# A change to a kernel

A Trainium2 kernel in raw Bass. Each change is traced through the code before it is run; then its result is given, and at the end why.

## The inputs

The reference program's inputs, by name, type and shape:

~~~text
x: float32 [16, 128, 256]
ctx_512: float32 [16, 128, 128]
itok_BxS2xS_0_7: int32 [16, 128, 128]
L0_attn_Wq: float32 [256, 256]
L0_attn_bq: float32 [256]
L0_attn_Wk: float32 [256, 256]
L0_attn_bk: float32 [256]
L0_attn_Wv: float32 [256, 256]
L0_attn_bv: float32 [256]
L0_attn_Wo: float32 [256, 256]
L0_attn_bo: float32 [256]
L0_xattn_proj_in: float32 [8, 512, 256]
L0_xattn_proj_out: float32 [8, 256, 512]
L0_ffn_weight: float32 [256, 256]
~~~

## The kernel

This version passes the check below. Parts that the changes do not touch are left out, as marked.

~~~python
from contextlib import ExitStack
import concourse.bass as bass
from concourse import mybir
ALU = mybir.AluOpType
ACT = mybir.ActivationFunctionType
AX_X = mybir.AxisListType.X
F32 = mybir.dt.float32
BF16 = mybir.dt.bfloat16
F16 = mybir.dt.float16
I32 = mybir.dt.int32
P = 128
BATCH, SEQ, D = 16, 128, 256
HEADS = 16
DH = D // HEADS
TOPK = 32
EXPERTS, HIDDEN = 8, 512
CD = D // P
CH = HIDDEN // P
UB = 2
UT = UB * SEQ
UNITS = BATCH // UB
HG = P // DH
GROUPS = HEADS // HG
TILES = UB * GROUPS
QB = P // HG
BLOCKS = SEQ // QB
FREE_BLOCKS = TOPK // QB
HALF = BLOCKS // 2
STRIP = 32
STRIPS = [slice(i, i + STRIP) for i in range(0, P, STRIP)]
SH = STRIP // DH
VW = DH + 1
SCALE = DH ** -0.5
EPS = 1e-5
MASKED = -1e30
TAKEN = -3e38
ROUND = 1.5 * 2.0 ** 23
QPOS, QNEG = 7, 8
RING_STEPS = 2 * EXPERTS
STAGED = 2
EXPONENT = 1 << 23
def keys(j):
    return QB * (j + 1)
def pitch(half):
    return QB * (HALF * (half + 1) - 1)
def score_at(j):
    half, i = divmod(j, HALF)
    return (HI_FROM if half else 0) + pitch(half) * i
def prob_at(j):
    return 64 * j if j < HALF else 64 * HALF + P * (j - HALF)
P_COLS = prob_at(BLOCKS)
SEL_FROM = prob_at(FREE_BLOCKS)
HI_FROM = pitch(0) * (HALF - 1) + keys(HALF - 1)
S_COLS = HI_FROM + pitch(1) * (HALF - 1) + keys(BLOCKS - 1)
LO_FROM = 512 - HI_FROM
ROUNDS = TOPK // 8
STAGES = 2 * ROUNDS - 1
SEL_GROUP = (BLOCKS - FREE_BLOCKS) // 2
SEL_STEPS = 2 * STAGES
def expert_steps():
    steps = [("L1", 0, 0), ("L1", 0, 1)]
    for e in range(1, EXPERTS):
        steps += [("L1", e, 0), ("L2", e - 1, 0), ("L1", e, 1), ("L2", e - 1, 1)]
    return steps + [("L2", EXPERTS - 1, 0), ("L2", EXPERTS - 1, 1)]
SLOTS = 4 * EXPERTS
STEADY = {
# ... lines 67 to 77 left out
FIRST = STEADY | {
# ... lines 79 to 87 left out
SECOND = STEADY | {
# ... lines 89 to 96 left out
LAST = STEADY | {
# ... lines 98 to 105 left out
PREP_SLOTS = 6.0
PREP = {
# ... lines 108 to 110 left out
TILE_STEPS = (("pe", "scores"), ("act", "copy_scores"), ("act", "exp"), ("dve", "keep"), ("pe", "attend"),
              ("dve", "normalise"))
UNIT_STEPS = (
# ... lines 114 to 122 left out
PREP_STEPS = (("sp", "load_w"), ("act", "w_squares"), ("pe", "w_sum"), ("dve", "w_scale"), ("act", "w_high"),
              ("pool", "w1_low"), ("pool", "w2_low"))
def build_schedule():
    placed = []
    def put(slot, engine, name, v, *args):
        placed.append((slot, (engine, name, v, args)))
    for v in range(UNITS):
        at = FIRST if v == 0 else SECOND if v == 1 else LAST if v == UNITS - 1 else STEADY
        base = SLOTS * v
        for i, (kind, e, z) in enumerate(expert_steps()):
            s = base + at["experts"] + i
            put(s, "pe", kind, v, e, z)
            if kind == "L1":
                put(s + at["relu"], "act", "relu", v, e, z)
                put(s + at["h_low"], "pool", "h_low", v, e, z)
            elif z == 1:
                put(s + at["gate_out"], "act", "gate_out", v, e)
                put(s + at["gated_add"], "pool", "gated_add", v, e)
        for k in range(TILES):
            tile = base + SLOTS // TILES * k + at[f"shift{k}"]
            put(tile, "dve", "first_max", v, k)
            for r in range(STAGES):
                put(tile + at["select"] + r // 2 * at["pace"], "dve", "select", v, k, r)
            for engine, name in TILE_STEPS:
                put(tile + at[name], engine, name, v, k)
            for half, n in enumerate(("", "2")):
                put(tile + at["turn_probs" + n], "pe", "turn_probs", v, k, half)
                put(tile + at["copy_probs" + n], "act", "copy_probs", v, k, half)
            put(base + at["spread_q"] + k, "pool", "spread_q", v, k)
        for b in range(UB):
            put(base + at["gate_sums"] + b, "dve", "gate_sums", v, b)
        for engine, name in UNIT_STEPS:
            put(base + at[name], engine, name, v)
    for e in range(EXPERTS):
        for engine, name in PREP_STEPS:
# ... lines 158 to 161 left out
    for engine, name in (("act", "ffn_abs"), ("pe", "ffn_sum"), ("dve", "ffn_ternary")):
        put(PREP[name], engine, name, 0)
    return [step for _, step in sorted(placed, key=lambda x: x[0])]
SCHEDULE = build_schedule()
def decoder_layer(nc, x, xt, ctx_w, itok, wqt, bq, wkt, bk, wvt, bv, wot, bo, w1t, w2t, ffnt,
                  c_ident, c_hadamard, c_causal, c_heads, out):
    with ExitStack() as stack:
        def sb(name, shape, dt=F32):
            return stack.enter_context(nc.sbuf_tensor(name, shape, dt))
        def sem(name):
            return stack.enter_context(nc.semaphore(name))
        def bank(name):
            return stack.enter_context(nc.psum_tensor(name, [P, 512], F32))
# ... lines 175 to 193 left out
        ident_h = sb("ident_h", [P, P], BF16)
        causal = sb("causal", [P, HALF * QB])
        causal_h = sb("causal_h", [P, HALF * QB], BF16)
        head_mask = sb("head_mask", [P, SH])
        ones = sb("ones", [P, P])
        minus_half = sb("minus_half", [P, UB])
        xt_sb = sb("xt_sb", [P, CD, UT])
        qt_sb = sb("qt_sb", [P, GROUPS, UT])
        kt_sb = sb("kt_sb", [P, GROUPS, UT])
        q_spread = sb("q_spread", [P, TILES, BLOCKS, SH, QB])
        v_sb = sb("v_sb", [P, UB * HEADS, VW])
        s_sb = sb("s_sb", [P, 2, S_COLS])
# ... lines 206 to 209 left out
        p_sb = sb("p_sb", [P, 2, P_COLS])
        pt_sb = sb("pt_sb", [P, 2, HG, BLOCKS, QB])
        rsum = sb("rsum", [P, HG])
        o_sb = sb("o_sb", [P, UB, D])
# ... lines 214 to 245 left out
        ps_s = stack.enter_context(nc.psum_tensor("ps_s", [P, 1024], F32))
        ps_e = ps_s[:, 1024 - (P_COLS - SEL_FROM):1024]
        ps_pt, ps_misc = bank("ps_pt"), bank("ps_misc")
        ps_z = [bank("ps_z0"), bank("ps_z1")]
# ... lines 250 to 284 left out
        MISC = {
# ... lines 286 to 292 left out
        def walk(engine, step, eng):
            for e, name, v, args in SCHEDULE:
                if e == engine:
                    step(name, v, *args)
        def wait(eng, s, value):
            if value > 0:
                eng.wait_ge(s, value)
# ... lines 300 to 302 left out
            def rows(a):
                return a.rearrange("(c p) n -> p c n", p=P)
            def load_xt(v):
                for read in (q_ready, k_ready, v_ready):
                    wait(sp, read, v)
                sp.dma_start(xt_sb[:, :, :], rows(xt)[:, :, v * UT:(v + 1) * UT]).then_inc(s_xt, 16)
# ... lines 309 to 346 left out
        CONSTS = 5 * 16
        @block.gpsimd
        def _(pool):
            nc.gpsimd.memset(minus_half[:, :], -0.5)
            nc.gpsimd.memset(ones[:, :], 1.0)
            nc.gpsimd.memset(v_sb[:, :, DH:VW], 1.0)
            nc.gpsimd.memset(pt_sb[:, :, :, :, :], 0.0).then_inc(pool_const, 1)
            pool.wait_ge(s_const, CONSTS)
            def step(name, v, *args):
                if name == "spread_q":
# ... lines 357 to 361 left out
                    nc.gpsimd.tensor_tensor(
                        q_spread[:, k, :, :, :], q_in.broadcast_to([P, BLOCKS, SH, QB]),
                        head_mask[:, :].rearrange("p (a h c) -> p a h c", a=1, c=1).broadcast_to([P, BLOCKS, SH, QB]),
                        ALU.mult).then_inc(spread_ready, 1)
                elif name == "x_plus_bo":
# ... lines 367 to 390 left out
                    nc.gpsimd.tensor_tensor(lo[:, e, :, :], raw[:, e % STAGED, :, :], hi[:, e, :, :],
                                            ALU.subtract).then_inc(ready, 1)
                elif name == "gated_add":
                    e, = args
                    pool.wait_ge(go_done, EXPERTS * v + e + 1)
                    prev = x1 if e == 0 else acc
                    wait(pool, acc_done, EXPERTS * v + e)
                    if e == 0:
                        wait(pool, x2_ready, v)
                    nc.gpsimd.tensor_tensor(acc[:, :, :], go_sb[:, e % 2, :, :], prev[:, :, :], ALU.add)\
                        .then_inc(acc_done, 1)
                elif name == "ffn_residual":
                    pool.wait_ge(f_scaled, v + 1)
                    wait(pool, out_ready, v)
                    nc.gpsimd.tensor_tensor(t3[:, :, :], f_sb[:, :, :], x2[:, :, :], ALU.add).then_inc(t3_ready, 1)
                elif name in ("rstd1", "rstd2", "rstd3"):
                    i = int(name[-1]) - 1
                    pool.wait_ge(stat_step[i], 2 * (v + 1))
                    pool.sem_inc(pool_held, 1)
                    nc.gpsimd.tensor_scalar(var_eps[:, i, :], meanvar[:, i, :, 1], EPS, None, ALU.add)\
                        .then_inc(eps_added[i], 1)
                    pool.wait_ge(eps_added[i], v + 1)
                    nc.gpsimd.tensor_tensor(rstd[:, i, :], var_eps[:, i, :], minus_half[:, :], ALU.pow)\
                        .then_inc(rstd_ready[i], 1)
            walk("pool", step, pool)
        @block.scalar
        def _(act):
            act.wait_ge(s_const, CONSTS)
            act.activation(ident_h[:, :], ident[:, :], ACT.Copy)
            act.activation(causal_h[:, :], causal[:, :], ACT.Copy).then_inc(cast_done, 1)
            def step(name, v, *args):
                n = TILES * v + args[0] if name in ("exp", "copy_scores", "copy_probs") else None
                if name == "copy_q" or name == "copy_k":
                    ready, dst, bias, copied = ((q_ready, qt_sb, bq_sb, q_copied) if name == "copy_q"
                                                else (k_ready, kt_sb, bk_sb, k_copied))
                    act.wait_ge(ready, v + 1)
                    if name == "copy_q":
                        wait(act, spread_ready, TILES * v)
                    else:
                        wait(act, s_ready, TILES * v)
                    for g in range(GROUPS):
                        last = act.activation(dst[:, g, :], ps_misc[:, g * UT:(g + 1) * UT], ACT.Identity,
                                              bias=bias[:, g:g + 1])
                    last.then_inc(copied, 1)
                elif name == "copy_v":
                    act.wait_ge(v_ready, v + 1)
                    wait(act, pv_ready, TILES * v)
                    act.activation(v_sb[:, :, 0:DH], ps_misc[:, :].rearrange("p (h d) -> p h d", d=DH), ACT.Copy)\
                        .then_inc(v_copied, 1)
                elif name == "copy_scores":
                    k, = args
                    wait(act, p_ready, n - 1)
                    act.wait_ge(s_ready, n + 1)
                    act.activation(s_sb[:, k % 2, :], ps_s[:, LO_FROM:LO_FROM + S_COLS], ACT.Copy).then_inc(s_copied, 1)
                elif name == "exp":
                    k, = args
                    act.wait_ge(max_ready, n + 1)
                    act.sem_inc(act_held, 1)
                    act.activation(neg_max[:, k % 2, :], top8[:, k % 2, :, 0], ACT.Copy, scale=-SCALE)\
                        .then_inc(nmax_ready, 1)
                    act.wait_ge(nmax_ready, n + 1)
                    wait(act, pt_ready, 2 * n - 2)
                    if n < TILES * UNITS - 1:
                        act.wait_ge(s_copied, n + 2)
                    for j in range(BLOCKS):
                        m, at = QB * (j + 1), prob_at(j)
                        dst = p_sb[:, k % 2, at:at + m] if j < FREE_BLOCKS else ps_e[:, at - SEL_FROM:at - SEL_FROM + m]
                        last = act.activation(dst, s_sb[:, k % 2, score_at(j):score_at(j) + m], ACT.Exp,
                                              bias=neg_max[:, k % 2, j:j + 1], scale=SCALE)
                    last.then_inc(e_ready, 1)
                elif name == "copy_probs":
                    k, half = args
                    rows = P if half else P // 2
                    act.wait_ge(pt_ready, 2 * n + half + 1)
                    wait(act, pv_ready, n - 1)
                    act.activation(
                        pt_sb[0:rows, k % 2, :, HALF * half:HALF * (half + 1), :].rearrange("p h j q -> p j h q"),
                        ps_pt[0:rows, :].rearrange("p (j h q) -> p j h q", h=HG, q=QB), ACT.Copy)\
                        .then_inc(pt_copied, 1)
                elif name == "copy_ot":
                    act.wait_ge(ot_ready, v + 1)
                    if v == 0:
                        act.wait_ge(s_vo, 64)
                    for c in range(CD):
                        last = act.activation(ot_sb[:, c, :], ps_misc[:, c * UT:(c + 1) * UT], ACT.Identity,
                                              bias=bv_sb[:, c:c + 1])
                    last.then_inc(ot_copied, 1)
                elif name in ("x1t_high", "x2t_high"):
                    ready, dst, done = ((x1t_ready, x1t_hi, x1t_high) if name == "x1t_high"
                                        else (x2t_ready, x2t_hi, x2t_high))
                    act.wait_ge(ready, v + 1)
                    act.activation(dst[:, :, :], ps_misc[:, :].rearrange("p (c t) -> p c t", c=CD), ACT.Copy)\
                        .then_inc(done, 1)
                elif name == "relu":
                    e, z = args
                    i = RING_STEPS * v + 2 * e + z
                    act.wait_ge(l1_done, i + 1)
                    wait(act, l2_done, RING_STEPS * v + 2 * e - 2)
                    act.activation(h_hi[:, e % 2, 2 * z:2 * z + 2, :],
                                   ps_z[z][:, :].rearrange("p (c t) -> p c t", c=2), ACT.Relu)\
                        .then_inc(relu_done, 1)
                    wait(act, h_low_done, i - 1)
                    act.activation(h_raw[:, z, :, :],
                                   ps_z[z][:, :].rearrange("p (c t) -> p c t", c=2), ACT.Relu)\
                        .then_inc(relu_done, 1)
                elif name == "gate_out":
                    e, = args
                    act.wait_ge(l2_done, RING_STEPS * v + 2 * e + 2)
                    if e == 0:
                        act.wait_ge(gate_ready, v + 1)
                    wait(act, acc_done, EXPERTS * v + e - 1)
                    for b in range(UB):
                        last = act.activation(go_sb[:, e % 2, b, :], ps_o[e % 2][:, b * D:(b + 1) * D], ACT.Copy,
                                              scale=gate[:, b, e:e + 1])
                    last.then_inc(go_done, 1)
                elif name == "ffn_abs":
                    act.wait_ge(s_ffnw, 32)
                    act.activation(tmp_a[:, :, :], ffn_sb[:, :, :], ACT.Abs).then_inc(ffn_abs, 1)
                    act.activation(had_h[:, :, :], had_sb[:, :, :], ACT.Copy).then_inc(had_cast, 1)
                elif name == "w_squares":
                    e, = args
                    act.wait_ge(w_loaded[e % STAGED], 32 * (e // STAGED + 1))
                    act.activation(w1_hi[:, e, :, :], w1_raw[:, e % STAGED, :, :], ACT.Square,
                                   accum_out=w_sq[:, e, 0:1])
                    act.activation(w2_hi[:, e, :, :], w2_raw[:, e % STAGED, :, :], ACT.Square,
                                   accum_out=w_sq[:, e, 1:2]).then_inc(w_squared, 1)
                elif name == "w_high":
                    e, = args
                    act.wait_ge(w_step, 3 * (e + 1))
                    act.activation(w1_hi[:, e, :, :], w1_raw[:, e % STAGED, :, :], ACT.Copy,
                                   scale=w_pow[:, e, 0:1]).then_inc(w_high_ready, 1)
                    act.activation(w2_hi[:, e, :, :], w2_raw[:, e % STAGED, :, :], ACT.Copy,
                                   scale=w_pow[:, e, 1:2]).then_inc(w_high_ready, 1)
                elif name == "to_q4":
                    act.wait_ge(quant_step, 4 * (v + 1))
                    act.activation(q4[:, :, :], clipped[:, :, :], ACT.Copy, bias=-ROUND).then_inc(q4_ready, 1)
                elif name == "copy_q4t":
                    act.wait_ge(q4t_ready, v + 1)
                    act.activation(q4t[:, :, :], misc_h[:, 0:CD * UT].rearrange("p (c t) -> p c t", c=CD), ACT.Copy)\
                        .then_inc(q4t_copied, 1)
            walk("act", step, act)
        @block.tensor
        def _(pe):
            misc_before = [None]
            def take_misc(name, v, k=0):
                if misc_before[0] is not None:
                    s, per_unit, count, v0, k0 = misc_before[0]
                    pe.wait_ge(s, v0 * per_unit + count(k0))
                misc_before[0] = (*MISC[name], v, k)
            def project(w, ready):
                for g in range(GROUPS):
                    for c in range(CD):
                        last = pe.matmul(ps_misc[:, g * UT:(g + 1) * UT], w[:, c, g * P:(g + 1) * P],
                                         xt_sb[:, c, :], start=c == 0, stop=c == CD - 1)
                last.then_inc(ready, 1)
            def rows_by(lhs_parts, rhs, ready):
                terms = [(lhs, c) for c in range(CD) for lhs in lhs_parts]
                for b in range(UB):
                    for n, (lhs, c) in enumerate(terms):
                        last = pe.matmul(ps_misc[:, b * D:(b + 1) * D], lhs[:, c, b * SEQ:(b + 1) * SEQ],
                                         rhs[:, c, :], start=n == 0, stop=n == len(terms) - 1)
                last.then_inc(ready, 1)
            def turn(src, idn, ready, dst):
                for c in range(CD):
                    for b in range(UB):
                        last = pe.transpose(dst[:, c * UT + b * SEQ:c * UT + (b + 1) * SEQ],
                                            src[:, b, c * P:(c + 1) * P], idn[:, :])
                last.then_inc(ready, 1)
            def step(name, v, *args):
                if name in MISC:
                    take_misc(name, v, *args)
                if name == "q":
                    pe.wait_ge(s_xt, 16 * (v + 1))
                    project(wq_sb, q_ready)
                elif name == "k":
                    pe.wait_ge(s_xt, 16 * (v + 1))
                    project(wk_sb, k_ready)
                elif name == "v":
                    pe.wait_ge(s_xt, 16 * (v + 1))
                    if v == 0:
                        pe.wait_ge(s_vo, 64)
                    rows_by([xt_sb], wv_sb, v_ready)
                elif name == "ffn_sum":
                    pe.wait_ge(pool_const, 1)
                    pe.wait_ge(ffn_abs, 1)
                    for c in range(CD):
                        last = pe.matmul(ps_o[1][:, 0:D], ones[:, :], tmp_a[:, c, :], start=c == 0, stop=c == CD - 1)
                    last.then_inc(ffn_sum, 1)
                elif name == "scores":
                    k, = args
                    n = TILES * v + k
                    b, g = divmod(k, GROUPS)
                    if n == 0:
                        pe.wait_ge(cast_done, 1)
                    pe.wait_ge(spread_ready, n + 1)
                    pe.wait_ge(k_copied, v + 1)
                    wait(pe, p_ready, n - 1)
                    wait(pe, s_copied, n)
                    wait(pe, s_zeroed, 1)
                    pe.sem_inc(pe_held, 1)
                    for half in range(2):
                        for i in range(HALF):
                            j = HALF * half + i
                            to = LO_FROM + score_at(j)
                            for at in STRIPS:
                                pe.matmul(ps_s[at, to:to + keys(j)],
                                          q_spread[at, k, j, :, :].rearrange("p h q -> p (h q)"),
                                          kt_sb[at, g, b * SEQ:b * SEQ + keys(j)], start=i == 0, stop=True,
                                          skip_group_check=True)
                    for half in range(2):
                        to, step_by = LO_FROM + score_at(HALF * half) + keys(HALF * half), pitch(half) + QB
                        for at in STRIPS:
                            own = ps_s[at, to - step_by:to + (HALF - 1) * step_by].rearrange("p (i c) -> p i c", i=HALF)
                            last = pe.matmul(own[:, :, step_by - QB:step_by], ident_h[at, at],
                                             causal_h[at, :].rearrange("p (i c) -> p i c", i=HALF),
                                             start=False, stop=True, skip_group_check=True)
                    last.then_inc(s_ready, 1)
                elif name == "turn_probs":
                    k, half = args
                    n = TILES * v + k
                    pe.wait_ge(p_ready, n + 1)
                    wait(pe, pt_copied, 2 * n + half)
                    for i in range(HALF):
                        at = prob_at(HALF * half + i)
                        last = pe.transpose(ps_pt[:, i * P:(i + 1) * P], p_sb[:, k % 2, at:at + P], ident[:, :])
                    last.then_inc(pt_ready, 1)
                elif name == "attend":
                    k, = args
                    n = TILES * v + k
                    b, g = divmod(k, GROUPS)
                    pe.wait_ge(pt_copied, 2 * n + 2)
                    pe.wait_ge(v_copied, v + 1)
                    for h in range(HG):
                        for half in range(2):
                            rows = slice(HALF * QB * half, HALF * QB * (half + 1))
                            last = pe.matmul(ps_misc[rows, h * VW:(h + 1) * VW],
                                             pt_sb[:, k % 2, h, HALF * half:HALF * (half + 1), :]
                                             .rearrange("p j q -> p (j q)"),
                                             v_sb[:, b * HEADS + g * HG + h, :], start=True, stop=True)
                    last.then_inc(pv_ready, 1)
                elif name == "turn_o":
                    pe.wait_ge(o_ready, TILES * (v + 1))
                    turn(o_sb, ident, ot_ready, ps_misc)
                elif name == "out_proj":
                    pe.wait_ge(ot_copied, v + 1)
                    rows_by([ot_sb], wo_sb, y_ready)
                elif name == "turn_x1":
                    pe.wait_ge(x1_ready, v + 1)
                    turn(x1, ident, x1t_ready, ps_misc)
                elif name == "L1":
                    e, z = args
                    i = RING_STEPS * v + 2 * e + z
                    if e == 0 and z == 0:
                        pe.wait_ge(x1t_low, v + 1)
                    if v == 0:
                        pe.wait_ge(w1_low_ready, e + 1)
                    wait(pe, relu_done, 2 * i - 2)
                    for d in range(2):
                        at = (2 * z + d) * P
                        terms = [(w, x, c) for c in range(CD) for w, x in ((w1_lo, x1t_hi), (w1_hi, x1t_lo),
                                                                           (w1_hi, x1t_hi))]
                        for n, (w, x, c) in enumerate(terms):
                            last = pe.matmul(ps_z[z][:, d * UT:(d + 1) * UT], w[:, e, c, at:at + P], x[:, c, :],
                                             start=n == 0, stop=n == len(terms) - 1)
                    last.then_inc(l1_done, 1)
                elif name == "L2":
                    e, b = args
                    i = RING_STEPS * v + 2 * e + b
                    if v == 0:
                        pe.wait_ge(w2_low_ready, e + 1)
                    pe.wait_ge(h_low_done, RING_STEPS * v + 2 * e + 2)
                    wait(pe, go_done, EXPERTS * v + e - 1)
                    if v == 0 and e == 0:
                        pe.wait_ge(w_step, 3 * EXPERTS - 2)
                        pe.wait_ge(ffn_prep, 1)
                    terms = [(h, w, c) for c in range(CH) for h, w in ((h_lo, w2_hi), (h_hi, w2_lo), (h_hi, w2_hi))]
                    for n, (h, w, c) in enumerate(terms):
                        last = pe.matmul(ps_o[e % 2][:, b * D:(b + 1) * D],
                                         h[:, e % 2, c, b * SEQ:(b + 1) * SEQ], w[:, e, c, :],
                                         start=n == 0, stop=n == len(terms) - 1)
                    last.then_inc(l2_done, 1)
                elif name == "w_sum":
                    e, = args
                    if e == 0:
                        pe.wait_ge(pool_const, 1)
                    pe.wait_ge(w_squared, e + 1)
                    wait(pe, w_step, 3 * e - 2)
                    pe.matmul(ps_o[0][:, 0:2], ones[:, :], w_sq[:, e, :], start=True, stop=True)\
                        .then_inc(w_summed, 1)
                elif name == "turn_x2":
                    pe.wait_ge(x2_ready, v + 1)
                    turn(x2, ident, x2t_ready, ps_misc)
                elif name == "hadamard":
                    pe.wait_ge(x2t_low, v + 1)
                    pe.wait_ge(had_cast, 1)
                    rows_by([x2t_lo, x2t_hi], had_h, xh_ready)
                elif name == "turn_q4":
                    pe.wait_ge(q4_ready, v + 1)
                    turn(q4, ident_h, q4t_ready, misc_h)
                elif name == "ffn":
                    pe.wait_ge(q4t_copied, v + 1)
                    pe.wait_ge(ffn_prep, 3)
                    rows_by([q4t], tern_sb, f_ready)
            pe.wait_ge(s_qk, 32)
            walk("pe", step, pe)
        @block.vector
        def _(dve):
            V = nc.vector
            def layernorm_stats(i, src, v):
                for b in range(UB):
                    last = V.bn_stats(stats[:, i, b, :], src[:, b, :])
                last.then_inc(stat_step[i], 1)
                dve.wait_ge(stat_step[i], 2 * v + 1)
                dve.sem_inc(dve_held, 1)
                for b in range(UB):
                    last = V.bn_aggr(meanvar[:, i, b, :], stats[:, i, b, :])
                last.then_inc(stat_step[i], 1)
            def layernorm_apply(i, dst, src, v, ready):
                dve.wait_ge(rstd_ready[i], v + 1)
                dve.sem_inc(dve_held, 1)
                for b in range(UB):
                    last = V.tensor_scalar(dst[:, b, :], src[:, b, :], meanvar[:, i, b, 0:1], rstd[:, i, b:b + 1],
                                           ALU.subtract, ALU.mult)
                last.then_inc(ready, 1)
            def step(name, v, *args):
                if name == "first_max":
                    k, = args
                    n = TILES * v + k
                    dve.wait_ge(s_copied, n + 1)
                    wait(dve, e_ready, n - 1)
                    dve.sem_inc(dve_held, 1)
                    for j in range(BLOCKS):
                        last = V.max(top8[:, k % 2, j, :],
                                     s_sb[:, k % 2, score_at(j):score_at(j) + QB * (j + 1)])
                    last.then_inc(max_ready, 1)
                elif name == "select":
                    k, r = args
                    n = TILES * v + k
                    if r == 0:
                        dve.wait_ge(max_ready, n + 1)
                        wait(dve, p_ready, n)
                    for i, j in enumerate(range(FREE_BLOCKS, BLOCKS)):
                        m = QB * (j + 1)
                        t = taken[:, prob_at(j):prob_at(j) + m]
                        if r > 0 and i % SEL_GROUP == 0:
                            dve.wait_ge(sel_step, SEL_STEPS * n + 2 * (r - 1) + i // SEL_GROUP + 1)
                        if i % SEL_GROUP == 0:
                            dve.sem_inc(dve_held, 1)
                        if r % 2 == 1:
                            last = V.max(next8[:, j, :], t)
                        elif r == 0:
                            last = V.match_replace(t, top8[:, k % 2, j, :],
                                                   s_sb[:, k % 2, score_at(j):score_at(j) + m], TAKEN)
                        else:
                            last = V.match_replace(t, next8[:, j, :], t, TAKEN)
                        if i % SEL_GROUP == SEL_GROUP - 1:
                            last.then_inc(sel_step, 1)
                elif name == "keep":
                    k, = args
                    n = TILES * v + k
                    dve.wait_ge(e_ready, n + 1)
                    dve.wait_ge(sel_step, SEL_STEPS * (n + 1))
                    wait(dve, pt_ready, 2 * n - 2)
                    V.scalar_tensor_tensor(p_sb[:, k % 2, SEL_FROM:P_COLS], taken[:, SEL_FROM:P_COLS], TAKEN, ps_e,
                                           ALU.is_equal, ALU.mult).then_inc(p_ready, 1)
                elif name == "normalise":
                    k, = args
                    n = TILES * v + k
                    b, g = divmod(k, GROUPS)
                    dve.wait_ge(pv_ready, n + 1)
                    wait(dve, ot_ready, v)
                    pv = ps_misc[:, 0:HG * VW].rearrange("p (h c) -> p h c", c=VW)
                    V.reciprocal(rsum[:, :], pv[:, :, DH]).then_inc(rsum_ready, 1)
                    dve.wait_ge(rsum_ready, n + 1)
                    V.tensor_tensor(o_sb[:, b, g * P:(g + 1) * P].rearrange("p (h c) -> p h c", c=DH),
                                    pv[:, :, 0:DH],
                                    rsum[:, :].rearrange("p (h a) -> p h a", a=1).broadcast_to([P, HG, DH]),
                                    ALU.mult).then_inc(o_ready, 1)
                elif name == "ln1_stats":
                    dve.wait_ge(y_ready, v + 1)
                    dve.wait_ge(xb_ready, v + 1)
                    wait(dve, x1_ready, v)
                    V.tensor_tensor(t1[:, :, :], ps_misc[:, :].rearrange("p (b n) -> p b n", b=UB),
                                    xb_sb[:, :, :], ALU.add).then_inc(t1_ready, 1)
                    dve.wait_ge(t1_ready, v + 1)
                    layernorm_stats(0, t1, v)
                elif name == "ln1_apply":
                    wait(dve, x1t_ready, v)
                    wait(dve, acc_done, EXPERTS * (v - 1) + 1)
                    layernorm_apply(0, x1, t1, v, x1_ready)
                elif name == "gate_sums":
                    b, = args
                    dve.wait_ge(s_ctx, 32 * (v + 1))
                    for e in range(EXPERTS):
                        last = V.scalar_tensor_tensor(gate_part[:, b, e, :], itok_sb[:, b, :], float(e),
                                                      ctx_sb[:, b, :], ALU.is_equal, ALU.mult,
                                                      accum_out=gate_raw[:, b, e:e + 1])
                    last.then_inc(gate_summed, 1)
                elif name == "gate_scale":
                    dve.wait_ge(gate_summed, UB * (v + 1))
                    dve.wait_ge(w_undo_step, 2)
                    wait(dve, go_done, EXPERTS * v)
                    undo = w_undo[:, :].rearrange("p (b e) -> p b e", b=1).broadcast_to([P, UB, EXPERTS])
                    V.tensor_tensor(gate[:, :, :], gate_raw[:, :, :], undo, ALU.mult).then_inc(gate_ready, 1)
                elif name in ("x1t_low", "x2t_low"):
                    high, hi, lo, done = ((x1t_high, x1t_hi, x1t_lo, x1t_low) if name == "x1t_low"
                                          else (x2t_high, x2t_hi, x2t_lo, x2t_low))
                    dve.wait_ge(high, v + 1)
                    V.tensor_tensor(lo[:, :, :], ps_misc[:, :].rearrange("p (c t) -> p c t", c=CD), hi[:, :, :],
                                    ALU.subtract).then_inc(done, 1)
                elif name == "ffn_ternary":
                    dve.wait_ge(ffn_sum, 1)
                    V.tensor_scalar(wscale[:, :], ps_o[1][:, 0:D], 1.0 / D, 1e-5, ALU.mult, ALU.max)\
                        .then_inc(ffn_prep, 1)
                    dve.wait_ge(ffn_prep, 1)
                    for c in range(CD):
                        V.scalar_tensor_tensor(tmp_a[:, c, :], wscale[:, :], 0.5, ffn_sb[:, c, :], ALU.mult,
                                               ALU.is_lt)
                        last = V.scalar_tensor_tensor(tmp_b[:, c, :], wscale[:, :], -0.5, ffn_sb[:, c, :], ALU.mult,
                                                      ALU.is_gt)
                    last.then_inc(ffn_prep, 1)
                    dve.wait_ge(ffn_prep, 2)
                    V.tensor_tensor(tern_sb[:, :, :], tmp_a[:, :, :], tmp_b[:, :, :], ALU.subtract)\
                        .then_inc(ffn_prep, 1)
                elif name == "w_scale":
                    e, = args
                    dve.wait_ge(w_summed, e + 1)
                    V.tensor_scalar(w_ms[:, e, :], ps_o[0][:, 0:2], 1.0 / (HIDDEN * D), 1e-36, ALU.mult, ALU.max)\
                        .then_inc(w_step, 1)
                    dve.wait_ge(w_step, 3 * e + 1)
                    V.tensor_scalar(w_half[:, e, :], w_ms[:, e, :].bitcast(I32), 24, None, ALU.logical_shift_right)\
                        .then_inc(w_step, 1)
                    dve.wait_ge(w_step, 3 * e + 2)
                    V.tensor_scalar(w_pow[:, e, :].bitcast(I32), w_half[:, e, :], -float(EXPONENT),
                                    190.0 * EXPONENT, ALU.mult, ALU.add).then_inc(w_step, 1)
                    if e == EXPERTS - 1:
                        dve.wait_ge(w_step, 3 * EXPERTS)
# ... lines 828 to 867 left out
                elif name == "ln3_apply":
                    dve.wait_ge(s_store, 16 * (v + 1))
                    layernorm_apply(2, out_sb, t3, v, out_ready)
            V.memset(ps_s[:, :], 0.0).then_inc(s_zeroed, 1)
            for b in (taken, p_sb):
                last = V.memset(b[:], 0.0)
# ... lines 874 to 876 left out
_INPUTS = ["x", "xt", "ctx_w", "itok", "wqt", "bq", "wkt", "bk", "wvt", "bv", "wot", "bo", "w1t", "w2t", "ffnt",
           "c_ident", "c_hadamard", "c_causal", "c_heads"]
def kernel(x, ctx_512, itok_BxS2xS_0_7, L0_attn_Wq, L0_attn_bq, L0_attn_Wk, L0_attn_bk, L0_attn_Wv, L0_attn_bv,
# ... lines 880 to 887 left out
    def by_chunk(bias):
        return np.asarray(bias).reshape(CD, P).T
    row, col = np.arange(P)[:, None], np.arange(P)[None, :]
    arrays = {
# ... lines 892 to 901 left out
        "c_causal": np.tile(np.where(col[:, :QB] > row % QB, MASKED, 0.0), (1, HALF)).astype(np.float32),
        "c_heads": (row // DH % SH == col[:, :SH]).astype(np.float32),
    }
    arrays = {f"in_{n}": np.ascontiguousarray(arrays[n]) for n in _INPUTS}
    nc = bacc.Bacc("TRN2", target_bir_lowering=False, num_devices=1)
    args = [nc.dram_tensor(n, a.shape, mb.dt.from_np(a.dtype), kind="ExternalInput").ap() for n, a in arrays.items()]
    out = nc.dram_tensor("out", (BATCH, SEQ, D), mb.dt.float32, kind="ExternalOutput").ap()
# ... lines 909 to 912 left out
~~~

## The check

Each version is built for the chip and then run in the instruction-level simulator with its race detector on. The run must end, and the outputs must be finite and agree with the reference within bounds. A version can fail by a data race, a semaphore race, a deadlock, NaN or inf, wrong values, a read of memory that it has not written, or a refusal by the build. The simulator fills memory that was never written with NaN and refuses most reads of bytes that still belong to an earlier tile. The race detector takes semaphore waits and drains, with what follows from them, as order. Queue order serves between TensorE's matmuls and transposes, except in the row-tile case below; on another engine it does not order a compute instruction's write after an earlier compute instruction's read, whatever the distance. It also counts as data races, when nothing orders them, two engines on one PSUM bank and 32-partition quadrant, reads included; two matmuls from different row tiles of one tiling mode into one bank and quadrant; and two Pool instructions in which different Q7 cores both read or both write the same 16 partitions, the cores being counted from each operand's start partition. A wait on an engine's compute instruction covers its earlier compute instructions. Most reads of SBUF or PSUM bytes last written under another tensor's name are refused, padding included.

## Change 1, to the kernel above

~~~diff
--- before.py
+++ after.py
@@ -588,19 +588,20 @@
                     wait(pe, s_copied, n)
                     wait(pe, s_zeroed, 1)
                     pe.sem_inc(pe_held, 1)
-                    for half in range(2):
-                        for i in range(HALF):
+                    for i in range(HALF):
+                        for half in range(2):
                             j = HALF * half + i
                             to = LO_FROM + score_at(j)
-                            for at in STRIPS:
-                                pe.matmul(ps_s[at, to:to + keys(j)],
+                            for s, at in enumerate(STRIPS):
+                                pe.matmul(ps_s[STRIPS[s ^ half], to:to + keys(j)],
                                           q_spread[at, k, j, :, :].rearrange("p h q -> p (h q)"),
                                           kt_sb[at, g, b * SEQ:b * SEQ + keys(j)], start=i == 0, stop=True,
                                           skip_group_check=True)
                     for half in range(2):
                         to, step_by = LO_FROM + score_at(HALF * half) + keys(HALF * half), pitch(half) + QB
-                        for at in STRIPS:
-                            own = ps_s[at, to - step_by:to + (HALF - 1) * step_by].rearrange("p (i c) -> p i c", i=HALF)
+                        for s, at in enumerate(STRIPS):
+                            own = ps_s[STRIPS[s ^ half], to - step_by:to + (HALF - 1) * step_by]\
+                                .rearrange("p (i c) -> p i c", i=HALF)
                             last = pe.matmul(own[:, :, step_by - QB:step_by], ident_h[at, at],
                                              causal_h[at, :].rearrange("p (i c) -> p i c", i=HALF),
                                              start=False, stop=True, skip_group_check=True)
@@ -624,7 +625,7 @@
                         for half in range(2):
                             rows = slice(HALF * QB * half, HALF * QB * (half + 1))
                             last = pe.matmul(ps_misc[rows, h * VW:(h + 1) * VW],
-                                             pt_sb[:, k % 2, h, HALF * half:HALF * (half + 1), :]
+                                             pt_sb[:, k % 2, h ^ SH * half, HALF * half:HALF * (half + 1), :]
                                              .rearrange("p j q -> p (j q)"),
                                              v_sb[:, b * HEADS + g * HG + h, :], start=True, stop=True)
                     last.then_inc(pv_ready, 1)
~~~

### Trace

1. The diff, hunk by hunk.
 - Scores loop: the order becomes `for i` outside, `for half` inside. The output strip becomes `STRIPS[s ^ half]`; the operands stay at strip `at`. Buffers: ps_s, q_spread, kt_sb. `start=i == 0` is kept.
 - Causal loop: the output strip of `own` becomes `STRIPS[s ^ half]`; ident_h and causal_h stay at `at`.
 - Attend: the head index of pt_sb becomes `h ^ SH * half`. ps_misc and v_sb indices stay.
 - No semaphore, wait, pool or shape changes.

2. Constants. DH=16, HG=8, GROUPS=2, TILES=4, QB=16, BLOCKS=8, FREE_BLOCKS=2, HALF=4, SH=2. pitch(0)=48 and pitch(1)=112. HI_FROM = 144+64 = 208, LO_FROM = 304, S_COLS = 208+336+128 = 672. Half 0 occupies ps_s columns 304..511, all in its first bank. Half 1 occupies 512..975, all in its second bank.

3. Which tiles write where. For half 0, row strip s writes column strip s in the first bank. For half 1, row strips 0,1,2,3 write column strips 1,0,3,2 in the second bank. Could two row tiles meet in one bank and quadrant? Bank 0 quadrant q sees only row tile q, and bank 1 quadrant q sees only row tile q^1. The causal matmuls use the same pairing: half 1, s=0 reads ident_h[0:32, 0:32] and writes quadrant 1 of bank 1, as the scores did with row tile 0. Tile n+1 repeats the pairing. No printed transpose or other matmul targets ps_s. The forbidden row-tile conflict therefore does not arise, and queue order holds between the score and its causal addition, since both come from the same row tile.

4. Is an off-diagonal array tile legal? The Trainium skill's TensorE page takes the row position from the start of lhsT and rhs in SBUF and the column position from the output start in PSUM, and states that row and column tiling compose as (32i, 32j). Here both inputs start at 32s, and the output starts at 32(s^half) with 32 partitions. lhsT has 2*16 = 32 columns, so M=32 matches. Positions such as (96,64) are of the allowed form. In the causal case bf16 meets bf16, as before.

5. Written bits under the new order. Trip i=0, half 0: columns 304..319, `start` true, clears bank 0 in quadrant s. Trip i=0, half 1: j=4, columns 512..591, `start` true, clears bank 1 in quadrant s^1. Trip i=1: j=1 to 352..383, then j=5 to 624..719, no start. Trip i=2: j=2 to 400..447, then j=6 to 736..847. Last trip i=3: j=3 to 448..511, then j=7 to 848..975. Does a start clear a group still needed? Each bank and quadrant receives exactly one start, as its first write, because the interleaved halves sit in different banks. Ranges within a bank are disjoint, so later blocks find clear bits and overwrite whatever stale exp data ps_e left.

6. Causal addresses. Half 0: to=320, step_by=64, view 256..511, last 16 of each 64 are 304..319, 368..383, 432..447, 496..511, the diagonal parts of j=0..3. Half 1: to=592, step_by=128, view 464..975, with touched chunks 576..591, 704..719, 832..847, 960..975. Bits are set there in the same quadrants by step 5, so these add. Does moving strips change the mask? c_causal depends on `row % QB`, which repeats in every 32-row strip, and ident_h[at, at] is a 32 by 32 identity. The mask is right at either strip.

7. Ordering with other engines. scores n waits `s_copied` n and `p_ready` n-1, so before tile n writes ps_s the copy of tile n-1 and the keep of tile n-2 are done. exp of n-1 waits `s_copied` n+1, which needs scores n finished and copied, before it writes ps_e at 384..1023. keep n-1 reads ps_e, and scores n+1 waits for `p_ready` n. At n=0, `wait(pe, s_zeroed, 1)` covers the memset. At the final tile, exp skips the absent `s_copied` and no later scores exist. All these waits cover all 128 partitions, so permuting quadrants opens nothing. `last` is still the half 1, strip 3 causal matmul. MATMULs complete in program order by the TensorE page, so its increment covers every earlier one.

8. Position of heads after the permutation. Row strip s holds heads 2s and 2s+1. For half 1 these land in strip s^1, at partition block h^2: head 0 at block 2, head 3 at block 1, head 7 at block 5. Half 0 keeps head h at block h. Every query block j belongs to one half, so within one block the partitions carry one consistent permutation.

9. Do softmax and selection care? first_max, select, exp and keep all work per partition and per block j: top8, next8, neg_max, taken, p_sb share the partition index. None names a head. ones, head_mask and the spread act before the matmul on the unchanged input side: q_spread strip s still contracts with kt_sb strip s, and the mask zeroes the other head's 16 rows. Scores stay correct per head, merely relocated.

10. Transposition. turn_probs puts partition (position, q) of block j into column (position, q) of ps_pt; copy_probs sends it to pt_sb[:, k%2, position, j, q]. Half 1 (j=4..7) thus stores head h at position h^2. copy_probs of half 0 still fills only key partitions 0..63, and the memset zeros remain above them.

11. Attend reads. Is the expression parsed as intended? Python multiplies before xor: `h ^ SH * half` is h ^ (2*half). First trip h=0: half 0 reads position 0, half 1 reads 2. Middle h=3: 3 then 1. Last h=7: 7 then 5. These invert step 8, stay in 0..7, and select j=4..7 for half 1. Output is ps_misc rows 64..127, columns h*17.., with V of head h. The shape stays [128,64] and the ones column of V gives that head's row sum. normalise then reads head h at the proper columns.

12. pt_sb reuse. Attend n waits `pt_copied` 2n+2, covering both halves and all positions. copy_probs n waits `pv_ready` n-1, which covers tile n-2 in the same slot, and the whole attend loop precedes that increment. Reading positions in another order is covered. Parts of step, build_schedule and kernel are left out; no printed consumer of per-head rows remains outside these steps.

13. Weighing. No fault was found. The riskiest new access is the half 1 write from row tile s into quadrant s^1. It is closed by bank separation: LO_FROM=304 places `score_at(4)` exactly at column 512. The matching relocation is undone by `h ^ SH * half`. The remaining risk is an unseen builder rule on off-diagonal tiles. Forecast: a pass.

Verdict before the run: it passes the check (chance of passing: 92 in 100).

### Result

The version passed the check. It also gave the right result on a Trainium2 chip.

## Why change 1 passed

A near version failed with a data race:

~~~text
PsumBankConflict: PSUM bank conflict (core 0): PE WRITE(ps_s) and the earlier PE WRITE(ps_s) both use PSUM bank 1, partitions 0-31, and nothing orders them: the earlier instruction is PE instruction #38 and engine PE is only synchronized with PE instructions through #8. PSUM collision: two Tensor Engine matmuls from different row tiles (stationary operands at SBUF partitions 32 and 0, tiling mode 32x32) write the same PSUM bank quadrant (partitions 0-31 and 0-31) without ordering. The PE array runs different row tiles of one tiling mode concurrently; on trn2 this is NRT error 1004 (PSUM_COLLISION) at 4 or more fp32 columns per matmul and silently wrong sums at 1-2 columns.
[cut]
~~~

From that version to this one:

~~~diff
--- before.py
+++ after.py
@@ -600,6 +600,7 @@
                     for half in range(2):
                         to, step_by = LO_FROM + score_at(HALF * half) + keys(HALF * half), pitch(half) + QB
-                        for at in STRIPS:
-                            own = ps_s[at, to - step_by:to + (HALF - 1) * step_by].rearrange("p (i c) -> p i c", i=HALF)
+                        for s, at in enumerate(STRIPS):
+                            own = ps_s[STRIPS[s ^ half], to - step_by:to + (HALF - 1) * step_by]\
+                                .rearrange("p (i c) -> p i c", i=HALF)
                             last = pe.matmul(own[:, :, step_by - QB:step_by], ident_h[at, at],
                                              causal_h[at, :].rearrange("p (i c) -> p i c", i=HALF),
~~~

The easiest place to break is the causal addition. Scores of half 1 from row tile s now land in `STRIPS[s ^ half]`, while `ident_h[at, at]` stays at strip s. With LO_FROM = 304, half 0 fills columns 304..511 and half 1 fills 512..975, so each half has its own bank. The line `own = ps_s[STRIPS[s ^ half], ...]` makes each causal matmul follow its score: in the second bank, quadrant 0 is written by row tile 1 alone, both times.

The near version kept `own = ps_s[at, ...]`. Row tile 0 then added the mask in bank 1, partitions 0-31, where row tile 1 had written scores. The message names that bank and quadrant and stationary operands at partitions 32 and 0; that they are a half 1 score and a half 1 causal matmul is likely, from the differing lines. The deciding rule is in the message, the check and the PSUM page: different row tiles of one mode must not write one bank and quadrant unordered, and TensorE queue order does not help.

Values hold because half 1 puts head h at block h^2 and `h ^ SH * half` reads it back. One `start` per bank and quadrant, at i=0, clears nothing needed.

The trace in hindsight. Step 3 decided it: it paired row tiles with quadrants per bank and included the causal matmuls, which is just what the near version lacked. Steps 5, 8 and 11 close the written bits and the head order; their columns and indices recount correctly. Step 9 is false in "ones, head_mask and the spread act before the matmul": `ones` is no operand of the scores; printed uses are `w_sum` and `ffn_sum`. Nothing rested on it. The pass and the chip run settle the doubt in step 13 about an "unseen builder rule on off-diagonal tiles". Step 12 noted left-out lines but did not rest on them.

To carry over. When a change moves the output strip of row-tiled matmuls, list for every PSUM bank and quadrant which row tile writes it, including later accumulating matmuls, and check that readers undo the move.
